# A change to a kernel

A Trainium2 kernel in raw Bass. Each change is traced through the code before it is run; then its result is given, and at the end why.

## The inputs

The reference program's inputs, by name, type and shape:

~~~text
r_dense: float32 [2048, 13]
r_sparse: int32 [2048, 26]
L0_rec_tables: float32 [26, 1250, 32]
L0_rec_lin_sparse_w: float32 [26, 1250]
L0_rec_lin_dense_w: float32 [13]
L0_rec_conv1_w: float32 [128, 676]
L0_rec_conv1_b: float32 [128]
L0_rec_conv2_w: float32 [128, 1664]
L0_rec_conv2_b: float32 [128]
L0_rec_cin_w: float32 [128, 1]
L0_rec_cin_b: float32 [1]
L0_rec_W1: float32 [845, 1024]
L0_rec_b1: float32 [1024]
L0_rec_W2: float32 [1024, 512]
L0_rec_b2: float32 [512]
L0_rec_W3: float32 [512, 256]
L0_rec_b3: float32 [256]
L0_rec_deep_w: float32 [256, 1]
L0_rec_deep_b: float32 [1]
L0_rec_bias: float32 [1]
~~~

## The kernel

This version passes the check below. Parts that the changes do not touch are left out, as marked.

~~~python
from contextlib import ExitStack
import numpy as np
import concourse.bass as bass
from concourse import mybir
F32 = mybir.dt.float32
F32R = mybir.dt.float32r
I32 = mybir.dt.int32
ALU = mybir.AluOpType
ACT = mybir.ActivationFunctionType
AX_X = mybir.AxisListType.X
P = 128
B, M, V, D, ND = 2048, 26, 1250, 32, 13
ROW = D + 1
TILES = B // P
STEP_D = 8
STEPS = D // STEP_D
Q = STEP_D // 2
COLS = STEP_D * P
CHUNK = 512
H = 64
PAIRS = M // 2
K1 = 3
NU = PAIRS + K1
F1N, F2N, F3N = 1024, 512, 256
KD = 7
DEEP_ROWS = M * ROW + ND
LAST_E = M * ROW - (KD - 1) * P
LAST_K = LAST_E + ND
X_LOADS = 2 * (KD + 1)
X_LOADED_AT = range(F1N // P, F1N // P + 4)
GROUPS = B // CHUNK
QUARTER = P // 4
PAIR_ROWS = ((1, slice(QUARTER, 3 * QUARTER)), (0, slice(0, QUARTER)), (0, slice(3 * QUARTER, P)))
# ... lines 34 to 36 left out
LAYER_ROWS = (KD, F1N // P, F2N // P)
HIDDEN = (F1N + F2N) // P
assert len(ACCS) % 2 == 0
PER_GROUP = 16
ORDER = [0, 1, 2, 3, 8, 4, 5, 9, 6, 7, 10, 11, 12]
BY_PE = (3, 4, 6, 7, 9, 10)
assert sorted(ORDER) == list(range(PAIRS))
BY_DMA = tuple(n for n in range(PAIRS) if n not in BY_PE)
STEP_WORK = (
# ... lines 46 to 49 left out
    ("first", 0),
    ("of_this", (0, 1, 2)),
    ("fill", (6, 7)),
    ("first", 1),
    ("fill", (9, 10)),
    ("of_this", (3, 4, 5, 6, 7)),
# ... lines 56 to 65 stand in the diff
        fills = [use for use in fills if not is_k(use)]
    if ahead == 0 or sl != SL_DEEP:
        fills = [use for use in fills if not is_d(use)]
    return fills
def is_k(use):
# ... lines 71 to 77 left out
assert all(group_of(BY_PE[i]) != group_of(BY_PE[i + 1]) for i in range(0, len(BY_PE), 2))
def fill_at(sl, use, ahead):
    return sum(len(step_fills(i, ahead)) for i in range(sl)) + step_fills(sl, ahead).index(use)
def before(place, ahead):
    past = [(-1, use) for use in step_fills(STEPS - 1, 1)]
    here = [(sl, use) for sl in range(STEPS) for use in step_fills(sl, ahead)]
    return (past + here)[len(past) + place - SLOTS]
TILE_FILLS = sum(len(step_fills(sl, 1)) for sl in range(STEPS))
assert TILE_FILLS % SLOTS == 0 and PRO_FILLS % SLOTS == 0
# ... lines 87 to 92 stand in the diff
    free = [r for r in rows if r not in pairs]
    for h in range(M):
# ... lines 95 to 101 stand in the diff
            return ctx.enter_context(nc.sbuf_tensor(name, shape, dt))
        def pb(name, shape, dt=F32):
            return ctx.enter_context(nc.psum_tensor(name, shape, dt))
        def sem(name):
            return ctx.enter_context(nc.semaphore(name))
        dense_rows = sb("dense_rows", [ND, B])
        x_hi = sb("x_hi", [P, KD, CHUNK], F32R)
        x_lo = sb("x_lo", [P, KD, CHUNK], F32R)
# ... lines 110 to 113 left out
        lin_sum = sb("lin_sum", [P, TILES])
# ... lines 115 to 128 left out
        IDX_N = TILES * M
        def at_start(n, first_col, pattern, **sizes):
            return sum2[:, first_col:first_col + n].rearrange(pattern, **sizes)
        raw_idx = at_start(IDX_N, 0, "p (t m) -> p t m", m=M).bitcast(I32)
        field_base = at_start(IDX_N, IDX_N, "p (t m) -> p t m", m=M).bitcast(I32)
        wrapped = at_start(IDX_N, 2 * IDX_N, "p (t m) -> p t m", m=M)
# ... lines 135 to 139 left out
        idx_all = sc("idx_all", [P, TILES, M], I32)
        idx_stage = sc("idx_stage", [P, M], I32)
        emb = sc("emb", [P, M, ROW])
        deep_t = sc("deep_t", [P, KD, P])
        deep_halves = sc("deep_halves", [P, 2, KD, P], F32R)
        sel = sc("sel", [P, NU, P], F32R)
        w1s = sc("w1s", [P, K1, P])
        w2s = sc("w2s", [P, PAIRS, H])
        sq = [sc(f"sq{k}", [P, COLS]) for k in range(K1)]
# ... lines 149 to 156 stand in the diff
        x0t = [sc(f"x0t{i}", [P, CHUNK], F32R) for i in range(STEPS)]
        xk = [sc(f"xk{i}", [P, COLS]) for i in range(2)]
        r1 = sc("r1", [P, STEPS + 1, CHUNK])
        r2 = sc("r2", [P, STEPS + 1, CHUNK])
        cin.close()
        w_hi.append(sb("w_hi1", [P, F1N // P, P], F32R))
        w_lo.append(sb("w_lo1", [P, F1N // P, P], F32R))
# ... lines 164 to 166 left out
        h3 = sb("h3", [P, F3N // P, B])
        bc = [pb(f"bc{i}", [P, COLS]) for i in range(SLOTS)]
        xn = pb("xn", [P, CHUNK])
        y2 = pb("y2", [P, CHUNK])
# ... lines 171 to 177 stand in the diff
        w2_loaded = sem("w2_loaded")
        deep_loaded = sem("deep_loaded")
        end_loaded = sem("end_loaded")
        w_loaded = [sem(f"w_loaded{i}") for i in range(2)]
        iota_done = sem("iota_done")
        idx_step = sem("idx_step")
        w1_step = sem("w1_step")
        pads_cleared = sem("pads_cleared")
        sel_rounded = sem("sel_rounded")
        bias_summed = sem("bias_summed")
# ... lines 188 to 200 stand in the diff
        squared = sem("squared")
        multiplied = sem("multiplied")
        contracted = sem("contracted")
        k_contracted = sem("k_contracted")
# ... lines 205 to 222 left out
        ALL_STEPS = TILES * STEPS
        def filled_by(t, sl, use, ahead):
            return t * TILE_FILLS + (PRO_FILLS + fill_at(sl, use, ahead) + 1)
        def slot_of(sl, use, ahead):
            return fill_at(sl, use, ahead) % SLOTS
# ... lines 228 to 237 left out
        GATHERED = 16 * M
        DEEP_N = len(DEEP_PARTS)
        FOLDS = 2
        SUMS = STEPS - 1 + FOLDS
        def over_tiles(eng, tile):
            tile(0, True, 2)
            with eng.Fori(1, TILES - 2) as t:
                tile(t, False, 2)
            tile(TILES - 2, False, 1)
            tile(TILES - 1, False, 0)
        N_ACC = len(ACCS)
        def over_groups(eng, group):
            group(0, True, False)
# ... lines 251 to 271 stand in the diff
                sp.dma_start(bias2[H * c:H * c + H, :], conv2_b[H:2 * H].rearrange("(p o) -> p o", o=1)).then_inc(w2_loaded, 16)
            for dst, src in ((dense_rows[:, :], dense_t),
                             (bd1[:, :], b1), (bd2[:, :], b2), (bd3[:, :], b3)):
                sp.dma_start(dst, src).then_inc(deep_loaded, 16)
            for dst, src in ((wdo[:, :], deep_w),
                             (cw1[0:H, :], cin_w[0:H, :]), (cw1[H:P, :], cin_w[0:H, :]),
                             (cw2[0:H, :], cin_w[H:2 * H, :]),
                             (cw2[H:P, :], cin_w[H:2 * H, :]),
                             (cwd[:, :], lin_dense.rearrange("(p o) -> p o", o=1)),
                             (sc3[:, :], scalars)):
                sp.dma_start(dst, src).then_inc(end_loaded, 16)
            def load_weights(a):
                layer, m = ACCS[a]
                sp.dma_start(w_raw[a % 2][:, 0:LAYER_ROWS[layer], :], (W1, W2, W3)[layer][m]).then_inc(w_loaded[a % 2], 16)
            for a in range(2):
                load_weights(a)
            sp.wait_ge(dense_lowered, 2)
            for i in range(2):
                cols = slice(i * COLS, (i + 1) * COLS)
                sp.dma_start(dense_halves[0, :, cols], dense_hi[i].bitcast(F32)).then_inc(dense_dumped, 16)
                sp.dma_start(dense_halves[1, :, cols], dense_lo[i].bitcast(F32)).then_inc(dense_dumped, 16)
            def hold():
                sp.sem_inc(sp_held, 1)
            def dump(t):
                sp.wait_ge(deep_copied, t * DEEP_N + DEEP_N)
                hold()
                sp.dma_start(x0_rows[bass.ds(t, 1), 0:(KD - 1) * P, :].rearrange("t (k p) b -> p (t k) b", p=P),
                             deep_t[:, 0:KD - 1, :]).then_inc(dumped, 16)
# ... lines 300 to 326 stand in the diff
                    for k in range(KD):
                        rows = P if k < KD - 1 else LAST_E
                        src = x0_halves[bass.ds(g * (CHUNK // P), CHUNK // P), i, k * P:k * P + rows, :]
                        loads.append((x[0:rows, k, :].bitcast(F32).rearrange("p (t b) -> p t b", b=P),
                                      src.rearrange("t p b -> p t b")))
                    loads.append((x[LAST_E:LAST_K, KD - 1, :].bitcast(F32), dense_halves[i, :, bass.ds(g * CHUNK, CHUNK)]))
                for dst, src in loads[part * X_LOADS // parts:(part + 1) * X_LOADS // parts]:
                    sp.dma_start(dst, src).then_inc(x_loaded, 16)
            def spread_by_dma(t, sl, i):
                for f, parts in PAIR_ROWS:
                    first = (2 * ORDER[BY_DMA[i]] + f) * ROW + sl * STEP_D
                    row = x0_rows[bass.ds(t, 1), first:first + STEP_D, :].rearrange("t d b -> t (d b)")
                    sp.dma_start(xb[i][parts, :], row.to_broadcast([parts.stop - parts.start, COLS])).then_inc(spread[i], 16)
            def tile(t, is_first, ahead):
                for sl in range(STEPS):
                    s = t * STEPS + sl
                    for i, n in enumerate(BY_DMA):
                        if not (is_first and sl == 0):
                            sp.wait_ge(contracted, contracted_by(s - 1, n))
                            hold()
# ... lines 347 to 358 stand in the diff
                        sp.wait_ge(dense_dumped, 64)
# ... lines 360 to 373 stand in the diff
                    if not (is_last and a + 2 >= N_ACC):
                        sp.wait_ge(w_low, g * N_ACC + (a + 1))
                        hold()
                        load_weights((a + 2) % N_ACC)
                    if a in X_LOADED_AT and not is_last:
                        if a == X_LOADED_AT[0]:
                            sp.wait_ge(acc_ready, g * N_ACC + F1N // P)
                            hold()
                        load_x(g + 1, a - X_LOADED_AT[0], len(X_LOADED_AT))
            over_groups(sp, deep_group)
            sp.wait_ge(row_ready, 1)
            sp.dma_start(out.rearrange("(g n) -> g n", n=CHUNK),
                         orow[0:32 * (GROUPS - 1) + 1:32, :]).then_inc(stored, 16)
            sp.wait_ge(stored, 16)
        @block.gpsimd
        def _(pool):
            nc.gpsimd.iota(field_base, [[0, TILES], [V, M]], base=0, channel_multiplier=0).then_inc(iota_done, 1)
            for x in x0t:
                nc.gpsimd.memset(x[:, :].bitcast(F32), 0.0).then_inc(pads_cleared, 1)
            def hold():
                pool.sem_inc(pool_held, 1)
# ... lines 395 to 407 stand in the diff
                pool.wait_ge(read, s * each + each)
                if sl > 1:
                    pool.wait_ge(step, t * SUMS + (sl - 1))
                nc.gpsimd.tensor_tensor(total, r[:, 0, :] if sl == 1 else total, r[:, sl, :], ALU.add).then_inc(step, 1)
                if sl == STEPS - 1:
                    pool.wait_ge(step, t * SUMS + (STEPS - 1))
                    nc.gpsimd.tensor_tensor(total[:, 0:2 * P], total[:, 0:2 * P], total[:, 2 * P:4 * P], ALU.add).then_inc(step, 1)
# ... lines 415 to 492 stand in the diff
                for sl in range(STEPS):
                    s = t * STEPS + sl
                    start = is_first and sl == 0
                    for n in range(PAIRS):
                        if n == 0:
                            dve.wait_ge(xk_made, s * 2 + 2)
                        if n in BY_PE:
                            dve.wait_ge(filled, filled_by(t, sl, n, ahead))
                            if not start:
                                dve.wait_ge(contracted, contracted_by(s - 1, n))
                            x = bc[slot_of(sl, n, ahead)]
                        else:
                            i = BY_DMA.index(n)
                            dve.wait_ge(spread[i], s * (16 * len(PAIR_ROWS)) + 16 * len(PAIR_ROWS))
# ... lines 507 to 516 stand in the diff
            def deep_group(g, is_first, is_last):
                for a in range(N_ACC):
                    if not (is_last and a == N_ACC - 1):
                        lower_w(g, a + 1)
                    if a < HIDDEN:
                        dve.wait_ge(h_high, g * HIDDEN + (a + 1))
                        nc.vector.tensor_tensor(h_lo[:, a, :], h_raw[a % 2][:, :], h_hi[:, a, :], ALU.subtract).then_inc(h_low, 1)
            over_groups(dve, deep_group)
        @block.tensor
        def _(pe):
            def turn_deep(slot, ks):
                rows = emb[:, :, :].rearrange("p m e -> p (m e)")
                for at, k in enumerate(ks):
                    n = min(P, M * ROW - k * P)
                    last = nc.tensor.transpose(bc[slot][0:n, at * P:(at + 1) * P], rows[:, k * P:k * P + n], idf[:, :])
                last.then_inc(filled, 1)
            def spread_pair(n, slot, x):
                for c in range(2):
                    first = H * c + (H // 2) * group_of(n)
                    rows = slice(first, first + H // 2)
                    last = nc.tensor.matmul(bc[slot][:, c * CHUNK:(c + 1) * CHUNK], sel[rows, ORDER[n], :], x[rows, :],
                                            start=True, stop=True)
                last.then_inc(filled, 1)
            def spread_sum(k, slot, x):
                for c in range(2):
                    rows = slice(H * c, H * c + H)
                    last = nc.tensor.matmul(bc[slot][:, c * CHUNK:(c + 1) * CHUNK], sel[rows, PAIRS + k, :], x[rows, :],
                                            start=True, stop=True)
                last.then_inc(filled, 1)
            def contract_k(c):
                cols = slice(c * CHUNK, (c + 1) * CHUNK)
                for k in range(K1):
                    last = nc.tensor.matmul(xn[:, :], w1s[:, k, :], sq[k][:, cols], start=(k == 0), stop=(k == K1 - 1))
                last.then_inc(k_contracted, 1)
            def contract(n):
                src = product(n)
                for c in range(2):
                    last = nc.tensor.matmul(y2[H * c:H * c + H, :], w2s[:, ORDER[n], :], src[:, c * CHUNK:(c + 1) * CHUNK],
                                            start=(n == 0), stop=(n == PAIRS - 1))
                last.then_inc(contracted, 1)
            def slot_free(t, sl, use, is_first, ahead):
                place = fill_at(sl, use, ahead)
                if is_first and place < SLOTS:
                    pe.wait_ge(squared, place + 1)
                    return
                at, held = before(place, ahead)
                s = t * STEPS + at
# ... lines 564 to 567 left out
                else:
                    pe.wait_ge(deep_rounded, t * DEEP_N + (DEEP_N + held[1] + 1))
            def fill(t, sl, use, ahead):
                slot = slot_of(sl, use, ahead)
                s = t * STEPS + sl
                if is_product(use):
                    spread_pair(use, slot, x0t[sl])
                elif is_k(use):
                    if use[1] == 0:
                        pe.wait_ge(x0_loaded[(sl + 1) % 2], (t * (STEPS // 2) + ((sl + 1) // 2 + 1)) * (16 * ROW_LOADS))
# ... lines 578 to 595 stand in the diff
            contract_k(1)
            pe.wait_ge(w2_loaded, W2_LOADED)
            def add_term(w, x, start=False, stop=False):
                for g in range(GROUPS):
                    last = nc.tensor.matmul(xn[32 * g:32 * g + 1, 0:CHUNK], w, x[:, g * CHUNK:(g + 1) * CHUNK],
                                            start=start, stop=stop, skip_group_check=True)
                return last
# ... lines 603 to 608 left out
            def tile(t, is_first, ahead):
                for sl in range(STEPS):
                    s = t * STEPS + sl
                    start = is_first and sl == 0
                    final = ahead == 0 and sl == STEPS - 1
                    there = step_fills(sl, ahead)
                    for kind, what in STEP_WORK:
                        if kind == "fill":
                            uses = [use for use in what if use in there]
                            for use in uses:
                                if is_product(use):
                                    slot_free(t, sl, use, is_first, ahead)
# ... lines 621 to 624 left out
                        elif kind == "of_last" and not start:
# ... lines 626 to 628 left out
                            if final:
                                pe.wait_ge(xn_read, ALL_STEPS * 2)
                                pe.wait_ge(end_loaded, END_LOADED)
                                pe.wait_ge(lin_done, TILES)
# ... lines 633 to 640 left out
                        elif kind == "first" and not final:
                            if what == 0:
                                pe.wait_ge(squared, squared_by(s, K1 - 1))
                            pe.wait_ge(xn_read, s * 2 + (2 + what))
                            contract_k(what)
                    if final:
                        pe.wait_ge(r1_step, TILES * SUMS)
# ... lines 648 to 652 left out
            def deep_group(g, is_first, is_last):
                for a, (layer, m) in enumerate(ACCS):
# ... lines 655 to 658 left out
                    rows = LAYER_ROWS[layer]
                    for k in range(rows):
                        part = x_tile(k) if layer == 0 else slice(0, P)
                        if layer == 0:
                            hi, lo, at = x_hi, x_lo, k
                            if m == 0 and k == 0:
                                pe.wait_ge(x_loaded, g * (16 * X_LOADS) + 16 * X_LOADS)
                        else:
                            hi, lo, at = h_hi, h_lo, (layer - 1) * (F1N // P) + k
                            if m == 0:
                                pe.wait_ge(h_high, g * HIDDEN + (at + 1))
                                pe.wait_ge(h_low, g * HIDDEN + (at + 1))
                        for i, (w, x) in enumerate(((w_hi, hi), (w_lo, hi), (w_hi, lo))):
                            last = nc.tensor.matmul(bc[a % 2][:, 0:CHUNK], w[a % 2][part, k, :], x[part, at, :],
                                                    start=(k == 0 and i == 0), stop=(k == rows - 1 and i == 2))
                    last.then_inc(acc_ready, 1)
            over_groups(pe, deep_group)
            pe.wait_ge(r2_step, TILES * SUMS)
            add_term(cw2[:, :], sum2)
            pe.wait_ge(act_done, GROUPS * N_ACC)
            for k in range(F3N // P):
                last = add_term(wdo[:, k:k + 1], h3[:, k, :], stop=(k == F3N // P - 1))
            last.then_inc(out_ready, 1)
        @block.scalar
        def _(act):
            act.wait_ge(sel_loaded, SEL_LOADED)
            for i in range(2):
                half = slice(i * NU // 2, (i + 1) * NU // 2)
                nc.scalar.activation(sel[:, half, :], hp[i][:, :].rearrange("p (u o) -> p u o", o=P), ACT.Copy).then_inc(sel_rounded, 1)
            act.wait_ge(deep_loaded, DEEP_LOADED)
            for i in range(2):
                nc.scalar.activation(dense_hi[i], dense_rows[:, i * COLS:(i + 1) * COLS], ACT.Copy).then_inc(dense_rounded, 1)
            act.wait_ge(w1_loaded, W1_LOADED)
            nc.scalar.activation(xk[0][:, 0:1], bias1[:, :], ACT.Sigmoid)
            def upper_w(g, a):
                act.wait_ge(w_loaded[a % 2], weights_by(g, a))
# ... lines 695 to 717 stand in the diff
                cols = slice(c * CHUNK, (c + 1) * CHUNK)
                nc.scalar.activation(xk[slot][0:H, cols], xn[0:H, :], ACT.Sigmoid, bias=bias1[0:H, :])
                nc.scalar.activation(xk[slot][H:P, cols], xn[0:H, :], ACT.Sigmoid, bias=bias1[0:H, :]).then_inc(xk_made, 1)
                nc.scalar.activation(r1[H * c:H * c + H, sl, :], xn[H:P, :], ACT.Sigmoid, bias=bias1[H:P, :]).then_inc(xn_read, 1)
            def read_y2(s, sl):
# ... lines 723 to 732 stand in the diff
            for c in range(2):
                act.wait_ge(k_contracted, c + 1)
                read_xn(0, 0, c)
            act.wait_ge(w2_loaded, W2_LOADED)
            def tile(t, is_first, ahead):
                for sl in range(STEPS):
                    s = t * STEPS + sl
                    start = is_first and sl == 0
                    there = step_fills(sl, ahead)
                    for kind, what in STEP_WORK:
                        if kind == "fill":
                            for use in what:
                                if is_k(use) and use in there:
                                    act.wait_ge(filled, filled_by(t, sl, use, ahead))
                                    act.wait_ge(k_contracted, k_contracted_by(s - 1, 1))
# ... lines 748 to 754 stand in the diff
                            if sl == STEPS - 1 and not is_first:
# ... lines 756 to 761 stand in the diff
                                if sl == STEPS - 1:
                                    act.wait_ge(r1_step, t * SUMS + 1)
                                if sl == 1 and not is_first:
                                    act.wait_ge(r1_step, t * SUMS - (SUMS - (STEPS - 1)))
                            read_xn((sl + 1) % 2, (sl + 1) % STEPS, what)
            over_tiles(act, tile)
            read_y2(ALL_STEPS - 1, STEPS - 1)
            act.wait_ge(r1_step, TILES * SUMS)
            act.wait_ge(r2_step, TILES * SUMS)
            def deep_group(g, is_first, is_last):
                for a, (layer, m) in enumerate(ACCS):
                    base = g * N_ACC
                    if not (is_last and a == N_ACC - 1):
                        if not (is_first and a == 0):
                            act.wait_ge(acc_ready, base + a)
                        upper_w(g, a + 1)
                    act.wait_ge(acc_ready, base + (a + 1))
                    bias = (bd1, bd2, bd3)[layer][:, m:m + 1]
                    if a >= HIDDEN:
                        nc.scalar.activation(h3[:, m, bass.ds(g * CHUNK, CHUNK)], bc[a % 2][:, 0:CHUNK], ACT.Tanh,
                                             bias=bias).then_inc(act_done, 1)
                    else:
                        if not (is_first and a < 2):
                            act.wait_ge(h_low, g * HIDDEN + (a - 1))
                        nc.scalar.activation(h_raw[a % 2][:, :], bc[a % 2][:, 0:CHUNK], ACT.Tanh, bias=bias).then_inc(act_done, 1)
                        act.wait_ge(act_done, base + (a + 1))
                        nc.scalar.activation(h_hi[:, a, :], h_raw[a % 2][:, :], ACT.Copy).then_inc(h_high, 1)
# ... lines 789 to 791 left out
            rows = slice(0, 32 * (GROUPS - 1) + 1)
            nc.scalar.activation(orow[rows, :], xn[rows, :], ACT.Identity, bias=bias_out[rows, :]).then_inc(row_ready, 1)
def kernel(r_dense, r_sparse, L0_rec_tables, L0_rec_lin_sparse_w, L0_rec_lin_dense_w, L0_rec_conv1_w,
# ... lines 795 to 799 left out
    f = np.asarray
    table = np.concatenate([f(L0_rec_tables).reshape(M * V, D), f(L0_rec_lin_sparse_w).reshape(M * V, 1)], axis=1)
    conv1 = f(L0_rec_conv1_w)
    w1t = np.concatenate([conv1.T, np.zeros((1, P), np.float32)])
    row_a = np.full((P, K1), M * M)
    row_b = np.full((P, K1), M * M)
    select = np.zeros((2, 2, PER_GROUP, 2, NU, P), np.float32)
    for (k, p), (h, m) in feature_pairs().items():
        row_a[p, k] = h * M + m
        if m != h:
            row_b[p, k] = m * M + h
# ... lines 811 to 816 left out
    by_field = conv1.reshape(P, M, M)
    by_pair = f(L0_rec_conv2_w)[H:].reshape(H, H, PAIRS, 2)
    w2 = np.stack([by_pair[:, p % H, :, second_of_pair(p)].T for p in range(P)])
    deep1 = np.zeros((KD * P, F1N), np.float32)
    deep1[:M * ROW].reshape(M, ROW, F1N)[:, :D] = f(L0_rec_W1)[:M * D].reshape(M, D, F1N)
    deep1[M * ROW:DEEP_ROWS] = f(L0_rec_W1)[M * D:]
    def by_tile(w):
        return w.reshape(-1, P, w.shape[1] // P, P).transpose(2, 1, 0, 3)
# ... lines 825 to 831 stand in the diff
        "W1": by_tile(deep1), "b1": f(L0_rec_b1).reshape(-1, P).T, "W2": by_tile(f(L0_rec_W2)), "b2": f(L0_rec_b2).reshape(-1, P).T, "W3": by_tile(f(L0_rec_W3)),
        "b3": f(L0_rec_b3).reshape(-1, P).T, "deep_w": f(L0_rec_deep_w).reshape(-1, P).T,
        "select": select.reshape(P, NU, P), "ident_f": np.eye(P, dtype=np.float32),
    }
    nc = _bacc.Bacc("TRN2", target_bir_lowering=False, num_devices=1)
    arrays, args = {}, []
    for name, a in ins.items():
        a = np.ascontiguousarray(a)
        arrays[name] = a
        args.append(nc.dram_tensor(name, a.shape, _mybir.dt.from_np(a.dtype), kind="ExternalInput").ap())
    args.append(nc.dram_tensor("result", (B,), _mybir.dt.float32, kind="ExternalOutput").ap())
    build(nc, *args)
    r = _run(nc, [arrays], core_ids=[0])
    return r.results[0]["result"]
~~~

## The check

Each version is built for the chip and then run in the instruction-level simulator with its race detector on. The run must end, and the outputs must be finite and agree with the reference within bounds. A version can fail by a data race, a semaphore race, a deadlock, NaN or inf, wrong values, a read of memory that it has not written, or a refusal by the build. The simulator fills memory that was never written with NaN and refuses most reads of bytes that still belong to an earlier tile.

## Change 1, to the kernel above

~~~diff
--- before.py
+++ after.py
@@ -56,10 +56,11 @@
 )
 LEFT = STEP_WORK[1][1]
 SL_DEEP = 1
-DEEP_PARTS = range(0, 3), range(3, 5), range(5, KD)
+DEEP_PARTS = range(0, 3), range(3, KD - 1), range(KD - 1, KD)
 SLOTS = 3
 PRO_FILLS = 6
 DUMPS = 2
+HALF_DUMPS = 3
 def step_fills(sl, ahead):
     fills = [use for kind, what in STEP_WORK if kind == "fill" for use in what]
     if ahead == 0 and sl == STEPS - 1:
@@ -87,6 +88,8 @@
 AHEAD = 8, 16, 23
 assert AHEAD[-1] <= M
 ROW_LOADS = 4
+FIRST_FIELDS = range(0, 12), range(12, 24), range(24, M)
+assert all((ks[-1] + 1) * P <= (fields[-1] + 1) * ROW for ks, fields in zip(DEEP_PARTS, FIRST_FIELDS[:-1]))
 def feature_pairs():
     rows = [(k, p) for k in range(K1) for p in range(P)]
     pairs = {(0, h): (h, h) for h in range(M)}
@@ -95,7 +98,7 @@
         for m in range(h + 1, M):
             pairs[free.pop(0)] = (h, m)
     return pairs
-def build(nc, table, sparse, dense_t, lin_dense, pair_a, pair_b, diag_a, diag_b, w2rows, conv1_b, conv2_b,
+def build(nc, table, sparse, dense_t, lin_dense, pair_a, pair_b, diag_ab, w2rows, conv1_b, conv2_b,
           cin_w, scalars, W1, b1, W2, b2, W3, b3, deep_w, select, ident_f, out):
     with ExitStack() as ctx:
         def sb(name, shape, dt=F32):
@@ -149,8 +152,7 @@
         hp = [sc(f"hp{i}", [P, COLS]) for i in range(len(BY_PE))]
         xb_all = sc("xb", [P, len(BY_DMA) * COLS])
         xb = [xb_all[:, i * COLS:(i + 1) * COLS] for i in range(len(BY_DMA))]
-        da = xb_all[0:M, 0:M * P]
-        db = xb_all[0:M, M * P:2 * M * P]
+        diag_w = xb_all[0:M, 0:2 * M * P]
         diag = xb_all[0:M, 2 * M * P:(2 * M + 1) * P]
         dense_hi = [hp[2 + i][0:ND, :].bitcast(F32R) for i in range(2)]
         dense_lo = [hp[4 + i][0:ND, :].bitcast(F32R) for i in range(2)]
@@ -171,7 +173,7 @@
         x0_rows = nc.dram_tensor("x0_rows", (TILES, M * ROW, P), F32, kind="Internal").ap()
         dense_halves = nc.dram_tensor("dense_halves", (2, ND, B), F32, kind="Internal").ap()
         x0_halves = nc.dram_tensor("x0_halves", (TILES, 2, M * ROW, P), F32, kind="Internal").ap()
-        idx_loaded = sem("idx_loaded")
+        idx_loaded = [sem(f"idx_loaded{i}") for i in range(2)]
         ident_loaded = sem("ident_loaded")
         sel_loaded = sem("sel_loaded")
         w1_loaded = sem("w1_loaded")
@@ -188,13 +190,17 @@
         idx_staged = sem("idx_staged")
         pool_held = sem("pool_held")
         sp_held = sem("sp_held")
+        act_held = sem("act_held")
+        first_gathered = [sem(f"first_gathered{i}") for i in range(len(DEEP_PARTS))]
         gathered = sem("gathered")
         lin_done = sem("lin_done")
         x0_loaded = [sem(f"x0_loaded{i}") for i in range(2)]
         deep_rounded = sem("deep_rounded")
         deep_lowered = sem("deep_lowered")
+        first_halves = sem("first_halves")
         halves_dumped = sem("halves_dumped")
         deep_copied = sem("deep_copied")
+        first_rows = sem("first_rows")
         dumped = sem("dumped")
         spread = [sem(f"spread{i}") for i in range(len(BY_DMA))]
         filled = sem("filled")
@@ -251,21 +257,34 @@
             with eng.Fori(1, GROUPS - 1) as g:
                 group(g, False, False)
             group(GROUPS - 1, False, True)
+        def rows_of(ks):
+            return slice(0, LAST_E if ks[-1] == KD - 1 else P)
         def x_tile(k):
             return slice(0, LAST_K if k == KD - 1 else P)
         def weights_by(g, a):
             return g * (16 * N_ACC // 2) + 16 * (a // 2 + 1)
         block = ctx.enter_context(nc.Block())
-        IDENT_LOADED, SEL_LOADED, W1_LOADED, W2_LOADED, DEEP_LOADED, END_LOADED = 16, 32, 80, 48, 64, 112
+        IDENT_LOADED, SEL_LOADED, W1_LOADED, W2_LOADED, DEEP_LOADED, END_LOADED = 16, 32, 64, 48, 64, 112
+        FIRST_HALVES, FIRST_ROWS = 80, 48
+        def load_rows(eng, t, sl, c):
+            first = sl * STEP_D + c * Q
+            for half in range(2):
+                rows = x0_halves[bass.ds(t, 1), half, :, :].rearrange("t (m e) b -> (t m) e b", e=ROW)
+                start = H * c + half
+                eng.dma_start(x0t[sl][start:start + 2 * M:2, :].bitcast(F32),
+                              rows[:, first:first + Q, :].rearrange("m d b -> m (d b)")).then_inc(x0_loaded[sl % 2], 16)
+        W1_STEPS = 6
         @block.sync
         def _(sp):
-            sp.dma_start(raw_idx, sparse.rearrange("(t p) m -> p t m", p=P)).then_inc(idx_loaded, 16)
+            idx = sparse.rearrange("(t p) m -> p t m", p=P)
+            for i, ts in enumerate((slice(0, 1), slice(1, TILES))):
+                sp.dma_start(raw_idx[:, ts, :], idx[:, ts, :]).then_inc(idx_loaded[i], 16)
             sp.dma_start(idf[:, :], ident_f).then_inc(ident_loaded, 16)
             for i in range(2):
                 half = slice(i * NU // 2, (i + 1) * NU // 2)
                 sp.dma_start(hp[i][:, :].rearrange("p (u o) -> p u o", o=P), select[:, half, :]).then_inc(sel_loaded, 16)
             for dst, src in ((bias1[:, :], conv1_b.rearrange("(p o) -> p o", o=1)), (w1a, pair_a), (w1b, pair_b),
-                             (da, diag_a), (db, diag_b)):
+                             (diag_w, diag_ab)):
                 sp.dma_start(dst, src).then_inc(w1_loaded, 16)
             sp.dma_start(w2s[:, :, :], w2rows).then_inc(w2_loaded, 16)
             for c in range(2):
@@ -300,27 +319,30 @@
                 sp.dma_start(x0_rows[bass.ds(t, 1), (KD - 1) * P:M * ROW, :].rearrange("t p b -> p (t b)"),
                              deep_t[0:LAST_E, KD - 1, :]).then_inc(dumped, 16)
             def await_dump(t):
-                sp.wait_ge(dumped, t * (16 * DUMPS) + 16 * DUMPS)
+                sp.wait_ge(dumped, t * (16 * DUMPS))
                 hold()
             def dump_halves(t):
-                sp.wait_ge(deep_lowered, t * 2 + 2)
+                sp.wait_ge(deep_lowered, t * DEEP_N + DEEP_N)
                 hold()
                 for i in range(2):
                     sp.dma_start(x0_halves[bass.ds(t, 1), i, 0:(KD - 1) * P, :].rearrange("t (k p) b -> p (t k) b", p=P),
                                  deep_halves[:, i, 0:KD - 1, :].bitcast(F32)).then_inc(halves_dumped, 16)
-                    sp.dma_start(x0_halves[bass.ds(t, 1), i, (KD - 1) * P:M * ROW, :].rearrange("t p b -> p (t b)"),
-                                 deep_halves[0:LAST_E, i, KD - 1, :].bitcast(F32)).then_inc(halves_dumped, 16)
-            def await_halves(t):
-                sp.wait_ge(halves_dumped, t * (32 * DUMPS) + 32 * DUMPS)
+                sp.dma_start(x0_halves[bass.ds(t, 1), :, (KD - 1) * P:M * ROW, :].rearrange("t i p b -> p (t i) b"),
+                             deep_halves[0:LAST_E, :, KD - 1, :].bitcast(F32)).then_inc(halves_dumped, 16)
+            def dump_first(part):
+                sp.wait_ge(deep_lowered, part + 1)
                 hold()
-            def load_rows(t, sl):
-                for half in range(2):
-                    rows = x0_halves[bass.ds(t, 1), half, :, :].rearrange("t (m e) b -> (t m) e b", e=ROW)
-                    for c in range(2):
-                        first = sl * STEP_D + c * Q
-                        start = H * c + half
-                        sp.dma_start(x0t[sl][start:start + 2 * M:2, :].bitcast(F32),
-                                     rows[:, first:first + Q, :].rearrange("m d b -> m (d b)")).then_inc(x0_loaded[sl % 2], 16)
+                k, k_end = DEEP_PARTS[part][0], DEEP_PARTS[part][-1] + 1
+                if k_end < KD:
+                    for i in range(2):
+                        sp.dma_start(x0_halves[0, i, k * P:k_end * P, :].rearrange("(k p) b -> p k b", p=P),
+                                     deep_halves[:, i, k:k_end, :].bitcast(F32)).then_inc(first_halves, 16)
+                    sp.dma_start(x0_rows[0, k * P:k_end * P, :].rearrange("(k p) b -> p k b", p=P),
+                                 deep_t[:, k:k_end, :]).then_inc(first_rows, 16)
+                else:
+                    sp.dma_start(x0_halves[0, :, k * P:M * ROW, :].rearrange("i p b -> p i b"),
+                                 deep_halves[0:LAST_E, :, k, :].bitcast(F32)).then_inc(first_halves, 16)
+                    sp.dma_start(x0_rows[0, k * P:M * ROW, :], deep_t[0:LAST_E, k, :]).then_inc(first_rows, 16)
             def load_x(g, part, parts):
                 loads = []
                 for i, x in enumerate((x_hi, x_lo)):
@@ -347,12 +369,6 @@
                         spread_by_dma(t, sl, i)
                         if i == 2 and sl == SL_DEEP + 1 and ahead > 0:
                             dump_halves(t + 1)
-                        if i == 3 and sl == SL_DEEP + 1 and ahead > 0:
-                            await_halves(t + 1)
-                        if i == 3 and (sl < 2 or ahead > 0):
-                            if is_first and sl == 0:
-                                sp.wait_ge(filled, PRO_FILLS)
-                            load_rows(t + (sl + 2) // STEPS, (sl + 2) % STEPS)
                     if sl == SL_DEEP and ahead > 0:
                         dump(t + 1)
                     if sl == 2 and ahead == 0:
@@ -360,14 +376,16 @@
                         load_x(0, 0, 1)
                 if ahead > 0:
                     await_dump(t + 1)
-            sp.wait_ge(w1_step, 7)
-            dump_halves(0)
-            dump(0)
             sp.wait_ge(pads_cleared, STEPS)
-            await_halves(0)
+            for part in range(DEEP_N):
+                dump_first(part)
+            sp.wait_ge(first_halves, FIRST_HALVES)
+            hold()
             for sl in range(2):
-                load_rows(0, sl)
-            await_dump(0)
+                load_rows(sp, 0, sl, 0)
+            sp.wait_ge(w1_step, W1_STEPS)
+            sp.wait_ge(first_rows, FIRST_ROWS)
+            hold()
             over_tiles(sp, tile)
             def deep_group(g, is_first, is_last):
                 for a in range(N_ACC):
@@ -395,13 +413,13 @@
             def stage(t):
                 hold()
                 nc.gpsimd.tensor_copy(idx_stage[:, :], idx_all[:, bass.ds(t, 1), :].rearrange("p a m -> p (a m)")).then_inc(idx_staged, 1)
-                pool.wait_ge(idx_staged, t + 1)
+                pool.wait_ge(idx_staged, t)
                 hold()
-            def gather(fields):
+            def gather(fields, landed):
                 for m in fields:
                     nc.gpsimd.indirect_dma_start(
                         out=emb[:, m, :], out_offset=None, in_=table,
-                        in_offset=bass.IndirectOffsetOnAxis(ap=idx_stage[:, m:m + 1], axis=0)).then_inc(gathered, 16)
+                        in_offset=bass.IndirectOffsetOnAxis(ap=idx_stage[:, m:m + 1], axis=0)).then_inc(landed, 16)
             def add_up(t, sl, r, step, read, each, out_sum):
                 s = t * STEPS + sl
                 total = r[:, STEPS, :]
@@ -415,78 +433,85 @@
                     pool.wait_ge(step, t * SUMS + STEPS)
                     nc.gpsimd.tensor_tensor(out_sum[:, bass.ds(t * P, P)], total[:, 0:P], total[:, P:2 * P], ALU.add).then_inc(step, 1)
             pool.wait_ge(idx_step, 4)
-            stage(0)
-            gather(range(M))
+            hold()
+            for fields, landed in zip(FIRST_FIELDS, first_gathered):
+                gather(fields, landed)
+            pool.wait_ge(idx_step, 8)
             def free_emb(t, dense_turned):
                 pool.wait_ge(filled, dense_turned)
                 pool.wait_ge(lin_done, t + 1)
                 stage(t + 1)
             free_emb(0, DEEP_N)
-            gather(range(AHEAD[2]))
+            gather(range(AHEAD[2]), gathered)
             def tile(t, is_first, ahead):
                 if ahead > 0:
-                    gather(range(AHEAD[2], M))
+                    gather(range(AHEAD[2], M), gathered)
                 if not is_first:
                     add_up(t - 1, STEPS - 1, r2, r2_step, y2_read, 1, sum2)
                 add_up(t, 1, r1, r1_step, xn_read, 2, sum1)
                 if ahead > 1:
                     free_emb(t + 1, filled_by(t, SL_DEEP, ("D", DEEP_N - 1), ahead))
-                    gather(range(AHEAD[0]))
+                    gather(range(AHEAD[0]), gathered)
                 add_up(t, 2, r1, r1_step, xn_read, 2, sum1)
                 add_up(t, 1, r2, r2_step, y2_read, 1, sum2)
                 if ahead > 1:
-                    gather(range(AHEAD[0], AHEAD[1]))
+                    gather(range(AHEAD[0], AHEAD[1]), gathered)
                 add_up(t, 3, r1, r1_step, xn_read, 2, sum1)
                 add_up(t, 2, r2, r2_step, y2_read, 1, sum2)
                 if ahead > 1:
-                    gather(range(AHEAD[1], AHEAD[2]))
+                    gather(range(AHEAD[1], AHEAD[2]), gathered)
             over_tiles(pool, tile)
             add_up(TILES - 1, STEPS - 1, r2, r2_step, y2_read, 1, sum2)
         @block.vector
         def _(dve):
-            dve.wait_ge(idx_loaded, 16)
-            nc.vector.tensor_scalar(wrapped, raw_idx, 0.0, float(V), ALU.is_lt, ALU.mult).then_inc(idx_step, 1)
-            dve.wait_ge(idx_step, 1)
-            nc.vector.tensor_tensor(wrapped, wrapped, raw_idx, ALU.add).then_inc(idx_step, 1)
-            dve.wait_ge(idx_step, 2)
-            nc.vector.tensor_scalar(wrapped, wrapped, 0.0, float(V - 1), ALU.max, ALU.min).then_inc(idx_step, 1)
-            dve.wait_ge(idx_step, 3)
-            dve.wait_ge(iota_done, 1)
-            nc.vector.tensor_tensor(idx_all[:, :, :], wrapped, field_base, ALU.add).then_inc(idx_step, 1)
+            def wrap(i, ts, made):
+                dve.wait_ge(idx_loaded[i], 16)
+                base = 4 * i
+                w = wrapped[:, ts, :]
+                nc.vector.tensor_scalar(w, raw_idx[:, ts, :], 0.0, float(V), ALU.is_lt, ALU.mult).then_inc(idx_step, 1)
+                dve.wait_ge(idx_step, base + 1)
+                nc.vector.tensor_tensor(w, w, raw_idx[:, ts, :], ALU.add).then_inc(idx_step, 1)
+                dve.wait_ge(idx_step, base + 2)
+                nc.vector.tensor_scalar(w, w, 0.0, float(V - 1), ALU.max, ALU.min).then_inc(idx_step, 1)
+                dve.wait_ge(idx_step, base + 3)
+                dve.wait_ge(iota_done, 1)
+                nc.vector.tensor_tensor(made, w, field_base[:, ts, :], ALU.add).then_inc(idx_step, 1)
+            wrap(0, slice(0, 1), idx_stage[:, :].rearrange("p (a m) -> p a m", a=1))
+            wrap(1, slice(1, TILES), idx_all[:, 1:TILES, :])
             for i in range(2):
                 dve.wait_ge(dense_rounded, i + 1)
                 nc.vector.tensor_tensor(dense_lo[i], dense_rows[:, i * COLS:(i + 1) * COLS], dense_hi[i],
                                         ALU.subtract).then_inc(dense_lowered, 1)
             dve.wait_ge(w1_loaded, W1_LOADED)
-            nc.vector.tensor_tensor(da, da, db, ALU.add).then_inc(w1_step, 1)
-            dve.wait_ge(w1_step, 1)
-            nc.vector.tensor_reduce(diag, da.rearrange("p (m o) -> p o m", o=P), AX_X, ALU.add).then_inc(w1_step, 1)
+            nc.vector.tensor_reduce(diag, diag_w.rearrange("p (o m) -> p o m", o=P), AX_X, ALU.add).then_inc(w1_step, 1)
             nc.vector.tensor_tensor(w1s[:, :, :], w1a, w1b, ALU.add).then_inc(w1_step, 1)
+            dve.wait_ge(w1_step, 2)
+            nc.vector.tensor_scalar(w1s[:, :, :], w1s[:, :, :], 0.5, None, ALU.mult).then_inc(w1_step, 1)
             dve.wait_ge(w1_step, 3)
-            nc.vector.tensor_scalar(w1s[:, :, :], w1s[:, :, :], 0.5, None, ALU.mult).then_inc(w1_step, 1)
+            nc.vector.tensor_scalar(diag, diag, -0.5, None, ALU.mult).then_inc(w1_step, 1)
             dve.wait_ge(w1_step, 4)
-            nc.vector.tensor_scalar(diag, diag, -0.5, None, ALU.mult).then_inc(w1_step, 1)
+            nc.vector.tensor_scalar(w1s[0:M, 0, :], w1s[0:M, 0, :], 4.0, None, ALU.mult).then_inc(w1_step, 1)
             dve.wait_ge(w1_step, 5)
-            nc.vector.tensor_scalar(w1s[0:M, 0, :], w1s[0:M, 0, :], 4.0, None, ALU.mult).then_inc(w1_step, 1)
-            dve.wait_ge(w1_step, 6)
             nc.vector.tensor_tensor(w1s[0:M, 0, :], w1s[0:M, 0, :], diag, ALU.add).then_inc(w1_step, 1)
             dve.wait_ge(end_loaded, END_LOADED)
             nc.vector.tensor_reduce(bias_out[:, :], sc3[:, :], AX_X, ALU.add).then_inc(bias_summed, 1)
             def sum_linear(t):
-                dve.wait_ge(gathered, t * GATHERED + GATHERED)
                 nc.vector.tensor_reduce(lin_sum[:, bass.ds(t, 1)], emb[:, 0:M, D], AX_X, ALU.add).then_inc(lin_done, 1)
-            sum_linear(0)
-            def lower_deep(t):
-                dve.wait_ge(deep_rounded, t * DEEP_N + DEEP_N)
-                for rows, ks in ((slice(0, P), slice(0, KD - 1)), (slice(0, LAST_E), slice(KD - 1, KD))):
-                    nc.vector.tensor_tensor(deep_halves[rows, 1, ks, :], deep_t[rows, ks, :],
-                                            deep_halves[rows, 0, ks, :], ALU.subtract).then_inc(deep_lowered, 1)
+            def lower_deep(ks):
+                rows, ks = rows_of(ks), slice(ks[0], ks[-1] + 1)
+                nc.vector.tensor_tensor(deep_halves[rows, 1, ks, :], deep_t[rows, ks, :],
+                                        deep_halves[rows, 0, ks, :], ALU.subtract).then_inc(deep_lowered, 1)
             def lower_w(g, a):
                 dve.wait_ge(w_high, g * N_ACC + (a + 1))
                 ks = slice(0, LAYER_ROWS[ACCS[a % N_ACC][0]])
                 nc.vector.tensor_tensor(w_lo[a % 2][:, ks, :], w_raw[a % 2][:, ks, :], w_hi[a % 2][:, ks, :],
                                         ALU.subtract).then_inc(w_low, 1)
-            lower_deep(0)
+            for i, ks in enumerate(DEEP_PARTS):
+                dve.wait_ge(deep_rounded, i + 1)
+                lower_deep(ks)
+            for i, fields in enumerate(FIRST_FIELDS):
+                dve.wait_ge(first_gathered[i], 16 * len(fields))
+            sum_linear(0)
             lower_w(0, 0)
             dve.wait_ge(dense_dumped, 64)
             def tile(t, is_first, ahead):
@@ -507,10 +532,12 @@
                             x = xb[i]
                         nc.vector.tensor_tensor(product(n)[:, :], x[:, :], xk[sl % 2][:, :], ALU.mult).then_inc(multiplied, 1)
                         if n == 3 and sl == SL_DEEP and ahead > 0:
+                            dve.wait_ge(gathered, t * GATHERED + GATHERED)
                             sum_linear(t + 1)
                         if n == 7 and sl == SL_DEEP and ahead > 0:
-                            dve.wait_ge(halves_dumped, t * (32 * DUMPS) + 32 * DUMPS)
-                            lower_deep(t + 1)
+                            dve.wait_ge(deep_rounded, t * DEEP_N + 2 * DEEP_N)
+                            for ks in DEEP_PARTS:
+                                lower_deep(ks)
             over_tiles(dve, tile)
             dve.wait_ge(r1_step, TILES * SUMS)
             dve.wait_ge(r2_step, TILES * SUMS)
@@ -578,18 +605,18 @@
                     spread_sum(use[1], slot, x0t[(sl + 1) % STEPS])
                 else:
                     if use[1] == 0:
-                        pe.wait_ge(gathered, t * GATHERED + 2 * GATHERED)
+                        pe.wait_ge(gathered, t * GATHERED + GATHERED)
                     turn_deep(slot, DEEP_PARTS[use[1]])
             pe.wait_ge(ident_loaded, IDENT_LOADED)
-            pe.wait_ge(gathered, GATHERED)
             for i, ks in enumerate(DEEP_PARTS):
+                pe.wait_ge(first_gathered[i], 16 * len(FIRST_FIELDS[i]))
                 turn_deep(i, ks)
             pe.wait_ge(sel_rounded, 2)
             pe.wait_ge(x0_loaded[0], 16 * ROW_LOADS)
             for k in range(K1):
                 pe.wait_ge(deep_rounded, k + 1)
                 spread_sum(k, k, x0t[0])
-            pe.wait_ge(w1_step, 7)
+            pe.wait_ge(w1_step, W1_STEPS)
             pe.wait_ge(squared, K1)
             contract_k(0)
             pe.wait_ge(xn_read, 1)
@@ -695,23 +722,12 @@
                 ks = slice(0, LAYER_ROWS[ACCS[a % N_ACC][0]])
                 nc.scalar.activation(w_hi[a % 2][:, ks, :], w_raw[a % 2][:, ks, :], ACT.Copy).then_inc(w_high, 1)
             upper_w(0, 0)
-            def turned_deep(slot, t, part, is_first=False):
+            def turned_deep(slot, part):
                 ks = DEEP_PARTS[part]
-                whole = len(ks) if ks[-1] < KD - 1 else len(ks) - 1
-                pieces = [(slice(0, P), ks[0], ks[0] + whole, 0)]
-                if whole < len(ks):
-                    pieces.append((slice(0, LAST_E), KD - 1, KD, whole * P))
-                if part == 0 and not is_first:
-                    act.wait_ge(dumped, t * (16 * DUMPS))
-                    act.wait_ge(halves_dumped, t * (32 * DUMPS))
-                for rows, k, k_end, at in pieces:
-                    src = bc[slot][rows, at:at + (k_end - k) * P].rearrange("p (k b) -> p k b", b=P)
-                    last = nc.scalar.activation(deep_t[rows, k:k_end, :], src, ACT.Copy)
-                last.then_inc(deep_copied, 1)
-                for rows, k, k_end, at in pieces:
-                    src = bc[slot][rows, at:at + (k_end - k) * P].rearrange("p (k b) -> p k b", b=P)
-                    last = nc.scalar.activation(deep_halves[rows, 0, k:k_end, :], src, ACT.Copy)
-                last.then_inc(deep_rounded, 1)
+                rows = rows_of(ks)
+                src = bc[slot][rows, 0:len(ks) * P].rearrange("p (k b) -> p k b", b=P)
+                nc.scalar.activation(deep_halves[rows, 0, ks[0]:ks[-1] + 1, :], src, ACT.Copy).then_inc(deep_rounded, 1)
+                nc.scalar.activation(deep_t[rows, ks[0]:ks[-1] + 1, :], src, ACT.Copy).then_inc(deep_copied, 1)
             def square(k, slot):
                 nc.scalar.activation(sq[k][:, :], bc[slot][:, :], ACT.Square).then_inc(squared, 1)
             def read_xn(slot, sl, c):
@@ -723,10 +739,13 @@
                 act.wait_ge(contracted, s * PAIRS + PAIRS)
                 nc.scalar.activation(r2[:, sl, :], y2[:, :], ACT.Sigmoid, bias=bias2[:, :]).then_inc(y2_read, 1)
             act.wait_ge(ident_loaded, IDENT_LOADED)
-            act.wait_ge(w1_step, 7)
             for i in range(DEEP_N):
                 act.wait_ge(filled, i + 1)
-                turned_deep(i, 0, i, True)
+                turned_deep(i, i)
+            act.wait_ge(first_halves, FIRST_HALVES)
+            act.sem_inc(act_held, 1)
+            for sl in range(2):
+                load_rows(act, 0, sl, 1)
             for k in range(K1):
                 act.wait_ge(filled, 3 + k + 1)
                 square(k, k)
@@ -748,7 +767,13 @@
                                     square(use[1], slot_of(sl, use, ahead))
                                 if is_d(use) and use in there:
                                     act.wait_ge(filled, filled_by(t, sl, use, ahead))
-                                    turned_deep(slot_of(sl, use, ahead), t + 1, use[1])
+                                    if use[1] == 0:
+                                        if is_first:
+                                            act.wait_ge(first_rows, FIRST_ROWS)
+                                        else:
+                                            act.wait_ge(dumped, t * (16 * DUMPS))
+                                            act.wait_ge(halves_dumped, t * (16 * HALF_DUMPS))
+                                    turned_deep(slot_of(sl, use, ahead), use[1])
                         elif kind == "of_last" and not start:
                             if sl == 1 and not is_first:
                                 act.wait_ge(r2_step, t * SUMS - (SUMS - 1))
@@ -756,6 +781,12 @@
                                 act.wait_ge(r2_step, t * SUMS - (SUMS - (STEPS - 1)))
                             read_y2(s - 1, (sl - 1) % STEPS)
                         elif kind == "first" and ("K", 0) in there:
+                            if what == 0 and (sl < 2 or ahead > 0):
+                                if sl == SL_DEEP + 1:
+                                    act.wait_ge(halves_dumped, t * (16 * HALF_DUMPS) + 16 * HALF_DUMPS)
+                                    act.sem_inc(act_held, 1)
+                                for c in range(2):
+                                    load_rows(act, t + (sl + 2) // STEPS, (sl + 2) % STEPS, c)
                             act.wait_ge(k_contracted, k_contracted_by(s, what))
                             if what == 0:
                                 act.wait_ge(multiplied, s * PAIRS + 1)
@@ -825,7 +856,7 @@
     ins = {
         "table": table, "sparse": f(r_sparse), "dense_t": f(r_dense).T, "lin_dense": f(L0_rec_lin_dense_w),
         "pair_a": w1t[row_a], "pair_b": w1t[row_b],
-        "diag_a": by_field.transpose(1, 2, 0).reshape(M, M * P), "diag_b": by_field.transpose(2, 1, 0).reshape(M, M * P),
+        "diag_ab": np.concatenate([by_field.transpose(1, 0, 2), by_field.transpose(2, 0, 1)], axis=2).reshape(M, 2 * M * P),
         "w2rows": w2, "conv1_b": f(L0_rec_conv1_b),
         "conv2_b": f(L0_rec_conv2_b), "cin_w": f(L0_rec_cin_w),
         "scalars": np.tile(np.concatenate([f(L0_rec_cin_b), f(L0_rec_deep_b), f(L0_rec_bias)]), (P, 1)),
~~~

### Trace

1. The hunks, in order.
 - Constants: `DEEP_PARTS` becomes 0..2, 3..5, 6. `HALF_DUMPS = 3`, `FIRST_FIELDS` and their assert are new.
 - Arguments: `diag_a, diag_b` become `diag_ab`. `da`, `db` become `diag_w` in `xb_all`.
 - Semaphores: `idx_loaded` becomes two. `act_held`, `first_gathered[3]`, `first_halves` and `first_rows` are new.
 - Constants and helpers: `W1_LOADED` is 64, `W1_STEPS` is 6. `rows_of` is new, and `load_rows` takes an engine and a half `c`.
 - SP: index load in two pieces, one load for the diagonal, `await_dump`, `dump_halves`, `dump_first`, no row loads in the loop, new prologue.
 - Pool: the first gathers read an `idx_stage` made by DVE; `stage` waits for `t`; `gather` takes a semaphore.
 - DVE: `wrap`, a shorter w1 chain, `lower_deep(ks)` without its wait, per-part prologue, loop waits.
 - PE: `gathered` thresholds, per-part waits.
 - ACT: `turned_deep` rewritten with its two copies exchanged, row loads moved here.
 - Host: `diag_ab`.

2. Parts and fields. Part 0 reads columns 0..383 of `emb` viewed as rows of 33; fields 0..11 end at 396. Part 1 ends at 768, fields up to 23 end at 792. Part 2 has LAST_E = 858 - 768 = 90 rows and needs fields 24 and 25. PE waits 192, 192 and 32 on the three semaphores in turn. Each part is turned only after its fields landed.

3. Index path. `wrap(0)` makes `idx_step` 1..4 and writes `idx_stage`; `wrap(1)` has base 4, waits 5, 6, 7 and makes 8. Pool waits 4 before the first gathers and 8 before any `stage`. Does `stage(1)` overwrite indices still in use? `free_emb(0, 3)` waits for `lin_done` 1, and DVE's `sum_linear(0)` follows waits on all three `first_gathered`. The gathers have landed. `stage(1)` makes `idx_staged` 1 and waits 1; `stage(15)` waits 15. The counts agree.

4. Diagonal weights. `by_field.transpose(1, 0, 2)` is [M, P, M]; joined on axis 2 it is [26, 128, 52], which `"p (o m) -> p o m"` with o=128 reads correctly, 6656 columns, ending where `diag` starts. Four DMAs give 64. The chain: reduce 1, add 2, halve 3, diag 4, scale 5, add 6, each dependent step behind its wait. SP waits for 6 before `over_tiles` overwrites `xb`, so `diag` is no longer needed then.

5. Dump counts. `dump_first`: two halves DMAs for each of parts 0 and 1, one for part 2, total 5 × 16 = 80 = `FIRST_HALVES`; rows 3 × 16 = 48. In the loop, tile 1 takes `dumped` to 32 and `halves_dumped` to 48. `await_dump(1)` waits 32, at t = 5 `await_dump(6)` waits 192, and the last, `await_dump(15)`, waits 480. ACT at t = 1 waits 32 and 48 before overwriting tile 1's parts. These agree. `gathered` now starts with tile 1, so `t * GATHERED + GATHERED` is right at 416 for t = 0.

6. Row loads. SP issues c = 0 and ACT c = 1, two DMAs each per slice: 64 on `x0_loaded[0]`, and ROW_LOADS is 4. ACT waits `first_halves` 80, whose DMAs follow SP's `pads_cleared` wait, so the memsets precede the loads too. ACT is an HWDGE issuer, as the Trainium skill's DMA page says. In the loop at sl = 2, ACT waits `halves_dumped` (t+1) × 48 before reading tile t+1's rows.

7. The exchanged copies. The removed code wrote `deep_t` first with `deep_copied`, then `deep_halves[.., 0, ..]` with `deep_rounded`. ACT now issues
 `nc.scalar.activation(deep_halves[rows, 0, ...], src, ACT.Copy).then_inc(deep_rounded, 1)`
 and then
 `nc.scalar.activation(deep_t[rows, ...], src, ACT.Copy).then_inc(deep_copied, 1)`.
 Who reads `deep_t`, and behind which wait? DVE runs
 `dve.wait_ge(deep_rounded, i + 1)` then `lower_deep(ks)`, which subtracts `deep_halves[rows, 0, ks, :]` from `deep_t[rows, ks, :]`.
 For i = 0, `deep_rounded` is 1 when only the `deep_halves` copy has completed. The write of `deep_t[:, 0:3, :]` is the next ACT instruction, and its completion raises only `deep_copied`, on which DVE does not wait.

8. Could another wait order them? Before this subtraction DVE waits on `idx_loaded`, `iota_done`, `idx_step`, dense, w1, `end_loaded`; none depends on ACT's deep copies. The Trainium skill's overview says engines run independently and meet only through semaphores. ACT's FIFO places part 0's `deep_t` copy ahead of part 1's `deep_rounded`, but DVE for part 0 needs only 1. For i = 2, the wait of 3 covers the copies of parts 0 and 1, while part 2's `deep_t[0:90, 6, :]` stays uncovered. Nothing closes it. In this prologue the bytes may also be not yet written.

9. The loop has the same shape. At t = 0 DVE waits `deep_rounded` 6, then lowers all three parts. Parts 0 and 1 of tile 1 are covered by FIFO order, but part 2's `deep_t` copy is issued after the sixth increment. At t = 14 the wait is for 48, with the same hole. SP's loop `dump` does wait for `deep_copied`, so that reader is closed.

10. Further readers. `dump_first` sends `deep_t` after `deep_lowered` part+1 alone, which is raised by the DVE subtraction and says nothing of the ACT copy; the rows DMA is therefore unordered with the write as well. On PE, `slot_free` ends with a wait on `deep_rounded` of the held part, after which a matmul writes `bc[slot]`, while ACT may still be reading that slot for `deep_t`. The Trainium skill's PSUM page warns that two engines on one bank and quadrant collide. In the prologue, `x0_loaded[0]` needs ACT's loads; their issue follows the copies, so PE is much later there.

11. Ranking. The `deep_t` write against DVE's read is unordered on every schedule and comes up in the first prologue part; DVE is normally released just as ACT starts the copy. Stale or NaN contents would be a consequence of the same missing order. Counts and shapes elsewhere hold, and no cycle of waits appears. The forecast is a data race on `deep_t`.

Verdict before the run: it fails with a data race (chance of passing: 4 in 100).

### Result

The version failed with a data race.

~~~text
RaceCondition: Single-core race (core 0)
READ(deep_t) without proper synchronization with prior op WRITE(deep_t) which is Activation instruction #8, but this READ is only synchronized with Activation instructions through #7.
Prior Instruction I-5469 : ACT Activation out=[dt.float32@deep_t_set:[[896, 128], [1, 384]]] in=[dt.float32@bc0_set:[[1024, 128], [1, 384]], 0, 1, 0] func=ActivationFunctionType.Copy  update:S[deep_copied]++1
Current Instruction I-1846 : DVE TensorTensor wait:S[deep_rounded]>=1 out=[dt.float32r@deep_halves_set+896:[[1792, 128], [1, 384]]] in=[dt.float32@deep_t_set:[[896, 128], [1, 384]], dt.float32r@deep_halves_set:[[1792, 128], [1, 384]]] op=AluOpType.subtract  update:S[deep_lowered]++1
~~~

## Trying a fix

Step 7 found it: Activation #8 is part 0's `deep_t` copy, and `S[deep_rounded]>=1` covers only through #7. Issuing `deep_t` first restores cover for DVE, and also for the `dump_first` and `slot_free` holes of step 10.

~~~diff
--- before.py
+++ after.py
@@ -727,6 +727,6 @@
                 rows = rows_of(ks)
                 src = bc[slot][rows, 0:len(ks) * P].rearrange("p (k b) -> p k b", b=P)
+                nc.scalar.activation(deep_t[rows, ks[0]:ks[-1] + 1, :], src, ACT.Copy).then_inc(deep_copied, 1)
                 nc.scalar.activation(deep_halves[rows, 0, ks[0]:ks[-1] + 1, :], src, ACT.Copy).then_inc(deep_rounded, 1)
-                nc.scalar.activation(deep_t[rows, ks[0]:ks[-1] + 1, :], src, ACT.Copy).then_inc(deep_copied, 1)
             def square(k, slot):
                 nc.scalar.activation(sq[k][:, :], bc[slot][:, :], ACT.Square).then_inc(squared, 1)
~~~

Each `deep_rounded` increment now follows both copies in ACT's queue, so it covers the DVE read, the rows DMA behind `deep_lowered`, and PE's reuse of the slot. No count, wait or allocation changes. The remaining risk is a second fault that the early stop hid: the removed `w1_step` wait on ACT may have guarded storage in left-out lines, or the row loads shared by SP and ACT may race. The traced counts make a pass likely. Chance of passing: 84 in 100.

The patched version passed the check.

The run confirms that the patched version passes, and the check found no second fault behind the first; it was not run on a chip. The patch cures the fault, and also orders the loop's reads and the slot reuse, which no run tested alone. It gives up only the exchange of the two copies; the rest of the change stays. The forecast's worry about storage in left-out lines was a guess, and the check found nothing there.

## Why change 1 failed

An increment attached to an engine instruction fires when that instruction completes, so it says nothing of a later one. Before the change the `deep_t` copy came first, and `deep_rounded` stood for both copies because ScalarE's queue is strict FIFO.

A chip would be harmed too (not run): DVE could subtract from words of `deep_t` not yet written, and wrong low halves would go to `x0_halves`.

The trace in hindsight. The trace's forecast was right, and steps 7 and 8 decided it.

Step 2 is incomplete with "needs fields 24 and 25": part 2 starts at column 768, inside field 23 (759 to 791), which PE's second wait covers.

Step 10's "PE is much later there" is a timing guess, since `x0_loaded[0]` does not prove that part 2's `deep_t` copy has completed. Its other races, on the `dump_first` rows and on `bc[slot]`, and step 9's in the loop, are not named by the message. The patched version has none of them, because `deep_rounded` now comes from the last copy.

To carry over. When two instructions of one engine are exchanged, list every waiter on an increment that now fires earlier and check whether it, or work ordered only behind it, also relied on the other instruction's write or on the end of its read.
